# A change to a kernel

A Trainium2 kernel in raw Bass. Each change is traced through the code before it is run; then its result is given, and at the end why.

## The inputs

From the reference program:

~~~python
kernel_name = 'mk_decoder_postln_d1_seqx_r4_4ed880'
~~~

The reference program's inputs, by name, type and shape:

~~~text
x: float32 [4, 512, 512]
ctx_2048: float32 [4, 512, 512]
L0_attn_Wqkv: float32 [512, 1536]
L0_attn_bqkv: float32 [1536]
L0_attn_Wo: float32 [512, 512]
L0_attn_bo: float32 [512]
L0_xattn_w: float32 [512]
L0_xattn_u: float32 [512]
L0_ffn_gate_w: int32 [2048, 512]
L0_ffn_gate_scale: float32 [2048]
L0_ffn_up_w: int32 [2048, 512]
L0_ffn_up_scale: float32 [2048]
L0_ffn_down_w: int32 [512, 2048]
L0_ffn_down_scale: float32 [512]
~~~

## The kernel

This version passes the check below. Parts that the changes do not touch are left out, as marked.

~~~python
from contextlib import ExitStack
import concourse.bass as bass
from concourse import mybir
ALU = mybir.AluOpType
ACT = mybir.ActivationFunctionType
F32 = mybir.dt.float32
F16 = mybir.dt.float16
BF16 = mybir.dt.bfloat16
B, S, D, NH, HD, I = 4, 512, 512, 16, 32, 2048
P = 128
T = S // P
NG = B * T
NHG = 4 * NG
IT = I // P
WS = 64.0
SC = 1.0 / (float(HD) ** 0.5 * WS * WS)
EPS = 1e-5
EOFF = {0: 0, 1: 128, 2: 384, 3: 768}
FBANK = (0, 1, 2, 3, 4)
TRI = ((2,), (1, 3), (0,))
TOFF = {0: 0, 1: 512, 3: 896, 2: 1024}
TBASE = {0: 1024, 1: 512, 2: 0}
CHUNKS = ((0, 128), (512, 640), (1024, 1536), (128, 512), (640, 1024))
# ... lines 24 to 36 stand in the diff
    def __init__(self):
        self.order, self.slot, self.held_back, self.place = [], 0, [], {}
        self.bank, self.before, self.unfinished = {}, {}, set()
        self.owner = {k: None for k in range(8)}
        self.turns = {k: 0 for k in range(8)}
        self.n_units = 0
    def add(self, *piece):
        self.place[piece] = len(self.order)
        self.order.append(piece)
    def late(self, slots, task):
        self.held_back.append((self.slot + slots, task))
        self.held_back.sort(key=lambda x: x[0])
    def tick(self):
        self.slot += 1
        while self.held_back and self.held_back[0][0] <= self.slot:
            self.held_back.pop(0)[1]()
    def flush(self, until=None):
        while self.held_back and until not in self.place:
            self.held_back.pop(0)[1]()
    def unit(self, *piece, pool=GBANK):
        def emptied(k):
            last = self.owner[k]
            never = (2 if last in self.unfinished else 1) << 30
            return (self.place.get(EMPTIED[last[0]](*last[1:]), never) if last else -1, self.turns[k])
        k = min(pool, key=emptied)
        if self.owner[k]:
            self.flush(EMPTIED[self.owner[k][0]](*self.owner[k][1:]))
        self.n_units += 1
# ... lines 65 to 70 stand in the diff
    "later": lambda b: ("suf", b),
    "pv": lambda n: ("t2", n),
    "sv": lambda n: ("t1", n),
    "spread": lambda n, which: ("t3", n) if which else ("eb", n),
    "wo": lambda b, t: ("r1", b, t),
# ... lines 76 to 86 stand in the diff
    add, late, tick = tt.add, tt.late, tt.tick
    def qk_units(n):
        def part(kind, p):
            if p == 0:
                tt.unit("qk", n, kind)
                tt.unfinished.add(("qk", n, kind))
            add("qk", n, kind, p)
            if p == 2:
                tt.unfinished.discard(("qk", n, kind))
                late(1, lambda: add("high", n, kind))
                late(2, lambda: low(kind))
        def low(kind):
            add("low", n, kind)
            add("put", n, kind)
            if kind == "k":
                late(0, lambda: add("stack", n))
        return [lambda kind=kind, p=p: part(kind, p) for kind in "qk" for p in range(3)]
    def v_units(b):
        def part(t, p):
# ... lines 106 to 109 left out
            if p == 2:
                tt.unfinished.discard(("v", b, t))
                late(1, lambda: add("vtake", b, t))
                if t == T - 1:
                    late(4, later)
        def later():
            tt.unit("later", b)
            add("later", b)
            late(1, lambda: add("suf", b))
        return [lambda t=t, p=p: part(t, p) for t in range(T) for p in range(3)]
    def wo_units(b):
        def part(t, p):
            if p == 0:
                tt.flush(("ol", 4 * b + 3))
                tt.unit("wo", b, t)
                tt.unfinished.add(("wo", b, t))
            add("wo", b, t, p)
            if p == 2:
                tt.unfinished.discard(("wo", b, t))
                late(1, lambda: residual(t))
        def residual(t):
            add("r1", b, t)
            if t == T - 1:
                add("rstd", 0, b, 0, T)
                late(1, lambda: add("norm", 0, b, 0, T))
        return [lambda t=t, p=p: part(t, p) for t in range(T) for p in range(3)]
# ... lines 136 to 139 left out
        add("score", H, i)
    def weigh(H, i):
        add("weigh", H, i)
        late(2, lambda: add("exp", H, i))
    def turn(H, item):
# ... lines 145 to 151 stand in the diff
        if which == 0:
            late(1, lambda: add("eb", n))
    def normed(n, hold):
        def first():
            add("t1", n)
            add("t2", n)
        tt.unfinished.discard(("pv", n))
        late(2, first)
        return lambda: (late(1, lambda: add("t3", n)), late(1 + hold, lambda: add("oh", n)),
                        late(4 + hold, lambda: add("ol", n)))
    def wkv(b, c):
        def ek():
            if b or c:
                tt.flush(("divide", *divmod(T * b + c - 1, T), T - 1))
            add("ek", b, c)
        tt.flush(("norm", 0, b, 0, T))
        tt.unit("x1t", b, c)
        add("x1t", b, c)
        late(1, ek)
        late(2, lambda: add("scan_q", b, c))
        late(3, lambda: add("scan_p", b, c))
        for k in range(T):
            late(4 + k, lambda k=k: add("divide", b, c, k))
    def yt(b, t):
        def residual():
            add("r2", b, t)
            if t == T - 1:
                add("rstd", 1, b, 0, T)
                late(1, lambda: add("norm", 1, b, 0, T))
                if b + 1 < B:
                    add("load_ct", b + 1)
        tt.flush(("divide", b, T - 1, T - 1))
        tt.unit("yt", b, t)
        add("yt", b, t)
        late(3, residual)
    def x2t(b, c):
        tt.flush(("norm", 1, b, 0, T))
        tt.unit("x2t", b, c)
        add("x2t", b, c)
        add("x2h", b, c)
        add("x2l", b, c)
    def gu_parts(b, it, pools):
        def part(p):
            name = "gate" if p < 2 else "up"
            if p % 2 == 0:
                tt.unit(name, b, it, pool=pools[p // 2])
                tt.unfinished.add((name, b, it))
            add(name, b, it, p % 2)
            if p % 2:
# ... lines 201 to 207 stand in the diff
                add("hl", b, it)
        return [lambda p=p: part(p) for p in range(4)]
    def gu(b, it):
        for u in gu_parts(b, it, (FBANK, FBANK)):
            u()
    def y(b, t):
# ... lines 214 to 218 left out
        late(1, lambda: last(b, t))
# ... lines 220 to 232 left out
    tick()
    tick()
    add("split_w", 3)
    add("split_w", 4)
    for u in v_units(0):
        u()
        tick()
    for i in (3, 2, 1, 0):
        score(0, i)
        weigh(0, i)
        tick()
    extra = {}
    def at(n, slot, *piece):
        extra.setdefault((n, slot), []).append(piece)
    at(1, 1, "load_second")
    at(1, 6, "small")
    at(2, WOS, "split_wo")
    for k in range(T):
        at(3, 3, "load_f", "wu", k)
    for b in range(B):
        at(b + 1, 3, "load_rest", b)
# ... lines 254 to 273 stand in the diff
    rest = {}
    def finish(n, slot):
        g = (n + 1) % T
        s0 = NSLOT[g]
        if slot == s0:
# ... lines 279 to 282 left out
        if slot == s0 + SP2:
            spread(n, 1)
            rest[n]()
    for n in range(NG):
        b, g = divmod(n, T)
        qs = qk_units(n + 2) if n + 2 < NG else []
        if n == 0:
            todo = [(qk_units(1), 0, 6), (qs, 9, 16)]
        elif g == T - 1:
            vs = v_units(b + 1) if b + 1 < B else []
# ... lines 293 to 301 stand in the diff
            todo = [(wos[WCUT2:], W2, W3), (qs, QOFF, 16)]
        else:
            todo = [(qs, QOFF, 16)]
        per = [[] for _ in range(16)]
        for units, s0, s1 in todo:
            for k, u in enumerate(units):
                per[s0 + k * (s1 - s0) // len(units)].append(u)
        for slot in range(16):
            h, k = divmod(slot, 4)
            H = 4 * n + h
            tick()
            if H + 1 < NHG:
                score(H + 1, 3 - k)
            if n and slot == PVS:
                tt.unit("pv", n - 1)
                tt.unfinished.add(("pv", n - 1))
                add("pv", n - 1)
            if slot_turn[k] and H >= slot_turn[k][0]:
                turn(H - slot_turn[k][0], slot_turn[k][1])
            if H + 1 < NHG:
                weigh(H + 1, 3 - k)
            if n:
                finish(n - 1, slot)
            for u in per[slot]:
                u()
            for what, *a in extra.get((n, slot), ()):
# ... lines 328 to 334 left out
        late(1, lambda n=n: add("expand", n))
    for k in range(T):
        add("load_f", "wd", k)
    turn(NHG - 1, 2)
    tt.unit("pv", NG - 1)
    add("pv", NG - 1)
    spread(NG - 1, 0)
    tt.unit("sv", NG - 1)
    add("sv", NG - 1)
    rest[NG - 1] = normed(NG - 1, 0)
    tick()
    spread(NG - 1, 1)
# ... lines 347 to 384 stand in the diff
    def __init__(self, e):
        self.e, self.had = e, {}
    def wait_ge(self, sem, value):
        if self.had.get(id(sem), 0) < value:
            self.had[id(sem)] = value
            self.e.wait_ge(sem, value)
def decoder_layer(nc, xT, x, ctxT, wqkv, bqk, bv, wo, bo, wcol, ucol, gateT, gsc, upT, usc, downT, dsc,
                  cmask, ccnt, clt, out):
    with ExitStack() as ctx:
        build(nc, ctx, xT, x, ctxT, wqkv, bqk, bv, wo, bo, wcol, ucol, gateT, gsc, upT, usc, downT, dsc,
              cmask, ccnt, clt, out)
def build(nc, ctx, xT, x, ctxT, wqkv, bqk, bv, wo, bo, wcol, ucol, gateT, gsc, upT, usc, downT, dsc,
          cmask, ccnt, clt, out):
    def sb(stack, name, shape, dt):
        return stack.enter_context(nc.sbuf_tensor(name, shape, dt))
    wu = sb(ctx, "wu", [P, T, I], F16)
# ... lines 401 to 407 stand in the diff
    SUF = sb(ctx, "suf", [P, B, 16], F32)
    CNT, CLIP = sb(ctx, "cnt", [P, 16], F32), sb(ctx, "clip", [P, T], F32)
    BO = sb(ctx, "bo", [P, D], F32)
    DS = BO
    BQK, BV = sb(ctx, "bqk", [P, 8], F32), sb(ctx, "bv", [P, T], F32)
    WC, UC = sb(ctx, "wc", [P, T], F32), sb(ctx, "uc", [P, T], F32)
    EW, NMU, MU2 = sb(ctx, "ew", [P, T], F32), sb(ctx, "nmu", [P, T], F32), sb(ctx, "mu2", [P, T], F32)
    GS, US, GT, CC = (sb(ctx, n, [P, IT], F32) for n in ("gs", "us", "gt", "cc"))
    NT, HALF = sb(ctx, "nt", [P, 1], F32), sb(ctx, "half", [P, T], F32)
    NM, DEN, EM, D2 = (sb(ctx, n, [P, 4, 16], F32) for n in ("nm", "den", "em", "d2"))
    ST, MV = sb(ctx, "st", [P, 12, T, 6], F32), sb(ctx, "mv", [P, 12, T, 2], F32)
    VE, RS = sb(ctx, "ve", [P, 12, T], F32), sb(ctx, "rs", [P, 12, T], F32)
    with ExitStack() as a:
        wqh, wql = sb(a, "wqh", [P, T, 3 * D], F16), sb(a, "wql", [P, T, 3 * D], F16)
        QS, KS = sb(a, "qs", [P, 2, 4, S], F16), sb(a, "ks", [P, 2, 4, S], F16)
        XT = sb(a, "xt", [P, 2, S], F32)
        xh, xl = sb(a, "xh", [P, T, S], F16), sb(a, "xl", [P, T, S], F16)
        HILO = {"q": sb(a, "qhl", [P, 2, S], F16), "k": sb(a, "khl", [P, 2, S], F16)}
        VV = sb(a, "v", [P, 2, T, D], F32)
        EE = sb(a, "ee", [P, 7 * 1280], F32)
        RX, EX, EB = (sb(a, n, [P, S], F32) for n in ("rx", "ex", "eb"))
        oh, ol = sb(a, "oh", [P, T, S], F16), sb(a, "ol", [P, T, S], F16)
    with ExitStack() as f:
        wg = sb(f, "wg", [P, T, I], F16)
        RINGS = [(sb(f, f"th{k}", [P, S], F32), sb(f, f"hf{k}", [P, S], F32)) for k in (0, 1)]
        wd = sb(f, "wd", [P, IT, D], F16)
        x2h, x2l = sb(f, "x2h", [P, 2, T, S], F16), sb(f, "x2l", [P, 2, T, S], F16)
        HS = [(sb(f, f"hh{it}", [P, S], BF16), sb(f, f"hl{it}", [P, S], F16)) for it in range(IT)]
        sb(f, "pad1", [P, 15 * 256], F32)
        RINGS.append((sb(f, "th2", [P, S], F32), sb(f, "hf2", [P, S], F32)))
        YS = sb(f, "ys", [P, 2, D], F32)
    E = [EE[:, k * 1280:(k + 1) * 1280] for k in range(3)]
    ET = [EE[:, (k + 3) * 1280:(k + 4) * 1280] for k in range(4)]
    STG = EE[:, 0:T * 3 * D].rearrange("p (k n) -> p k n", k=T)
    PSB = ctx.enter_context(nc.psum_tensor("psb", [P, 8, 512], F32))
    SCR = nc.dram_tensor("parts", (NG, 2, 2, P, S), F16).ap()
# ... lines 444 to 446 left out
    WF = {"wu": (wu, upT), "wg": (wg, gateT), "wd": (wd, downT)}
    const_of = {"ident": (IDENT[:], cmask[:, S:S + P]), "mask": (MASK[:], cmask[:, 0:S]), "cnt": (CNT[:], ccnt[:, 0:16]),
                "clip": (CLIP[:], ccnt[:, 16:20]), "lt": (LT[:], clt), "bv": (BV[:], bv), "bo": (BO[:], bo),
                "wc": (WC[:], wcol), "uc": (UC[:], ucol), "gs": (GS[:], gsc), "us": (US[:], usc)}
    tt = timetable()
    bank, before = tt.bank, tt.before
    sems = {}
    def sem(name):
        if name not in sems:
            sems[name] = ctx.enter_context(nc.semaphore("s_" + name))
        return sems[name]
    count, done = {}, {}
    for name, *a in tt.order:
        if name in ("qk", "v", "wo", "gate", "up") and a[-1] != (1 if name in ("gate", "up") else 2):
            continue
        key = (name, a[0]) if name == "zero" else (name, "qk".index(a[1])) if name == "put" else name
        count[key] = count.get(key, 0) + 1
        a = a[:-1] if name in ("qk", "v", "wo", "gate", "up") else a
        done[(name, *a)] = count[key]
    def by(name, *a):
        return sem(name), done[(name, *a)]
# ... lines 468 to 475 left out
    def by_stack(n, kind):
        return sem(f"stack{kind}{n % 2}"), 64 * (n // 2 + 1)
    def by_norm(kind, b, t):
        return sem(f"norm{kind}"), 4 * b + t + 1
    def by_zero(name, k):
        return sem("zero_" + name), k + 1
# ... lines 482 to 488 left out
    def ring(b, it):
        z = b * IT + it
        return RINGS[z % 2 if z < EARLY else (z - EARLY) % 3]
    def ring_had(b, it):
        z = b * IT + it
        return max([k + 1 for k in range(z) if ring(0, k) is ring(b, it)], default=0)
    def parts_of(w):
        return [(c, a0, a1) for c, (a0, a1) in enumerate(CHUNKS) if a0 <= w < a1][0]
    def staged(b, k):
        return CT[:, k, :] if b == 0 and k >= 2 else XT[:, k % 2, :]
    block = ctx.enter_context(nc.Block())
    @block.tensor
    def _(e):
# ... lines 502 to 505 left out
        def qk(n, kind, p):
            b, g = divmod(n, T)
            c0 = (0 if kind == "q" else D) + g * P
            bk = bank["qk", n, kind]
# ... lines 510 to 515 left out
            for k in range(T):
                mm = e.matmul(PSB[:, bk, :], wt[:, k, c0:c0 + P], xt[:, k, :], start=(p == 0 and k == 0),
# ... lines 518 to 520 left out
        def v(b, t, p):
            bk = bank["v", b, t]
# ... lines 523 to 528 left out
            for k in range(T):
                mm = e.matmul(PSB[:, bk, :], xt[:, k, t * P:(t + 1) * P], wt[:, k, 2 * D:3 * D],
# ... lines 531 to 533 left out
        def later(b):
            bk = bank["later", b]
# ... lines 536 to 538 left out
            for g in range(T):
                for j in range(1, T):
                    mm = e.matmul(PSB[:, bk, 4 * g:4 * g + 4], VV[:, b % 2, j, g * P:(g + 1) * P],
                                  LT[:, P + 4 * j:P + 4 * j + 4], start=(j == 1), stop=(j == T - 1))
            mm.then_inc(sem("later"), 1)
        def score(H, i):
            n, h = divmod(H, 4)
            sl, w = n % 2, P * (i + 1)
            emptied(("score", H, i))
            pe.wait_ge(*by_stack(n, "q"))
            pe.wait_ge(*by_stack(n, "k"))
            e.matmul(PSB[:, bank["score", H, i], 0:w], QS[:, sl, h, i * P:(i + 1) * P], KS[:, sl, h, 0:w],
                     start=True, stop=True).then_inc(sem("score"), 1)
        def turn(H, item):
            bk, base = bank["turn", H, item], TBASE[item]
            blocks = [(j, i) for j in TRI[item] for i in range(j, T)]
            emptied(("turn", H, item))
            pe.wait_ge(*by("exp", H, min(i for _, i in blocks)))
            pe.wait_ge(*by_consts())
            for j, i in blocks:
                o = TOFF[j] - base + (i - j) * P
                mm = e.transpose(PSB[:, bk, o:o + P], E[H % 3][:, EOFF[i] + j * P:EOFF[i] + (j + 1) * P], IDENT[:])
            mm.then_inc(sem("turn"), 1)
        def pv(n):
            b, g = divmod(n, T)
# ... lines 564 to 569 stand in the diff
                    mm = e.matmul(PSB[32 * h:32 * h + 32, bk, j * P:S],
                                  VV[:, b % 2, j, g * P + 32 * h:g * P + 32 * h + 32],
                                  ET[h][:, TOFF[j]:TOFF[j] + (T - j) * P], start=(j == 0), stop=(j == T - 1))
            mm.then_inc(sem("pv"), 1)
        def sv(n):
            b, g = divmod(n, T)
# ... lines 576 to 578 left out
            for j in range(T):
                mm = e.matmul(PSB[:, bank["sv", n], j * P:(j + 1) * P], VV[:, b % 2, j, g * P:(g + 1) * P], LT[:, 0:P],
                              start=True, stop=True)
            mm.then_inc(sem("sv"), 1)
        def spread(n, which):
            emptied(("spread", n, which))
            pe.wait_ge(sem("rx" if which else "ex"), n + 1)
            src = RX if which else EX
            for i in range(T):
                mm = e.transpose(PSB[:, bank["spread", n, which], i * P:(i + 1) * P], src[:, i * P:(i + 1) * P], IDENT[:])
            mm.then_inc(sem(f"spread{which}"), 1)
        def wo_part(b, t, p):
            bk = bank["wo", b, t]
# ... lines 592 to 597 left out
            for k in range(T):
                mm = e.matmul(PSB[:, bk, :], ot[:, k, t * P:(t + 1) * P], wt[:, k, :], start=(p == 0 and k == 0),
# ... lines 600 to 602 left out
        def flip(name, b, k, src):
            for c in range(T):
                mm = e.transpose(PSB[:, bank[name, b, k], c * P:(c + 1) * P], src(c), IDENT[:])
            mm.then_inc(sem(name), 1)
        def gate_up(name, b, it, half):
            bk, wt, s = bank[name, b, it], wg if name == "gate" else wu, b % 2
            if half == 0:
# ... lines 610 to 612 left out
                pe.wait_ge(*by_zero("wg", T - 1))
                pe.wait_ge(*by_zero("wu", T - 1))
            for k in (2 * half, 2 * half + 1):
                for xt in (x2h, x2l):
                    mm = e.matmul(PSB[:, bk, :], wt[:, k, it * P:(it + 1) * P], xt[:, s, k, :],
                                  start=(k == 0 and xt is x2h), stop=(k == T - 1 and xt is x2l))
            if half:
                mm.then_inc(sem(name), 1)
# ... lines 621 to 628 stand in the diff
                mm = e.matmul(PSB[:, bk, :], HS[it][1][:, t * P:(t + 1) * P], wd[:, it, :], start=False,
                              stop=(it == IT - 1))
            mm.then_inc(sem("y"), 1)
        for name, *a in tt.order:
            if name == "qk":
# ... lines 634 to 640 left out
            elif name == "turn":
                turn(*a)
            elif name == "pv":
                pv(*a)
# ... lines 645 to 655 left out
            elif name == "yt":
                b, t = a
                emptied(("yt", b, t))
                pe.wait_ge(sem("y2"), 4 * b + 4)
                flip("yt", b, t, lambda c: CT[:, c, t * P:(t + 1) * P])
            elif name == "x2t":
                b, c = a
                emptied(("x2t", b, c))
                pe.wait_ge(*by_norm(1, b, T - 1))
                flip("x2t", b, c, lambda t: X[b][:, t, c * P:(c + 1) * P])
            elif name in ("gate", "up"):
# ... lines 667 to 670 left out
    def _(e):
# ... lines 672 to 678 left out
        def split_w(c):
            a0, a1 = CHUNKS[c]
            act.wait_ge(sem(f"w{c}"), 16)
            e.activation(wqh[:, :, a0:a1], STG[:, :, a0:a1], ACT.Copy, scale=WS).then_inc(sem("wh"), 1)
        def high(n, kind):
            col = BQK[:, T * "qk".index(kind) + n % T:T * "qk".index(kind) + n % T + 1]
# ... lines 685 to 688 left out
            e.activation(HILO[kind][:, 0, :], PSB[:, bank["qk", n, kind], :], ACT.Identity,
                         bias=col).then_inc(sem("high"), 1)
        def vtake(b, t):
            act.wait_ge(*by("v", b, t))
            if b >= 2:
                act.wait_ge(*by("pv", 4 * b - 5))
                act.wait_ge(*by("sv", 4 * b - 5))
            e.activation(VV[:, b % 2, t, :], PSB[:, bank["v", b, t], :], ACT.Copy,
                         scale=1.0 / WS).then_inc(sem("vtake"), 1)
        def exp(H, i):
            n, h = divmod(H, 4)
            col, dst = 4 * h + i, E[H % 3][:, EOFF[i]:EOFF[i] + P * (i + 1)]
            act.wait_ge(*by("weigh", H, i))
            e.activation(dst, dst, ACT.Exp, bias=NM[:, n % 4, col:col + 1], scale=-1.0,
                         accum_out=DEN[:, n % 4, col:col + 1]).then_inc(sem("exp"), 1)
        def et(H, item):
            n, h = divmod(H, 4)
            base, width = TBASE[item], P * sum(T - j for j in TRI[item])
            act.wait_ge(*by("turn", H, item))
            if n:
                act.wait_ge(*by("pv", n - 1))
            else:
                act.wait_ge(*by_split_w(len(CHUNKS) - 1))
            e.activation(ET[h][:, base:base + width], PSB[:, bank["turn", H, item], 0:width],
                         ACT.Copy).then_inc(sem("et"), 1)
        def emx(n):
            act.wait_ge(*by("weigh", 4 * n + 3, 0))
            act.wait_ge(sem("nt"), 1)
            e.activation(EM[:, n % 4, :], NM[:, n % 4, :], ACT.Exp, bias=NT[:, 0:1]).then_inc(sem("emx"), 1)
        def eb(n):
# ... lines 719 to 721 left out
            e.activation(EB[:], PSB[:, bank["spread", n, 0], :], ACT.Copy).then_inc(sem("eb"), 1)
        def o_high(n):
            b, g = divmod(n, T)
            act.wait_ge(*by("t3", n))
            if b:
                act.wait_ge(*by("wo", b - 1, T - 1))
            e.activation(oh[:, g, :], EB[:], ACT.Identity, bias=BV[:, g:g + 1]).then_inc(sem("oh"), 1)
# ... lines 729 to 743 stand in the diff
                act.wait_ge(*by("up", b - 2, IT - 1))
            if b == 0:
                act.wait_ge(*by("qk", NG - 1, "k"))
                act.wait_ge(*by("v", B - 1, T - 1))
            elif b == 1:
                act.wait_ge(*by_put(NG - 1, "q"))
                act.wait_ge(*by_put(NG - 1, "k"))
# ... lines 751 to 761 stand in the diff
                act.wait_ge(*by("y", b - 1, T - 1))
            elif it >= 4:
                act.wait_ge(*by("pv", NG - 1))
                act.wait_ge(*by("sv", NG - 1))
                act.wait_ge(*by("et", NHG - 1, 2))
            e.activation(HS[it][0][:], ring(b, it)[1][:], ACT.Copy).then_inc(sem("hh"), 1)
        for name, *a in tt.order:
# ... lines 769 to 778 left out
            elif name == "et":
                et(*a)
# ... lines 781 to 786 left out
            elif name == "split_wo":
                act.wait_ge(sem("wo_in"), 16)
                e.activation(woh[:], CT[:], ACT.Copy, scale=WS).then_inc(sem("woh"), 1)
            elif name == "small":
                act.wait_ge(*by_consts2())
                e.activation(EW[:], WC[:], ACT.Exp).then_inc(sem("ew"), 1)
            elif name == "ek":
                ek(*a)
            elif name == "x2h":
                x2_high(*a)
            elif name == "th":
                th(*a)
# ... lines 799 to 801 left out
    def _(e):
        dve = Waiting(e)
        def split_w(c):
            a0, a1 = CHUNKS[c]
            dve.wait_ge(sem("wh"), c + 1)
            for k in range(T):
                e.scalar_tensor_tensor(out=wql[:, k, a0:a1], in0=STG[:, k, a0:a1], scalar=WS, in1=wqh[:, k, a0:a1],
                                       op0=ALU.mult, op1=ALU.subtract).then_inc(sem("wl"), 1)
        def low(n, kind):
            col = BQK[:, T * "qk".index(kind) + n % T:T * "qk".index(kind) + n % T + 1]
            dve.wait_ge(*by("high", n, kind))
            e.scalar_tensor_tensor(out=HILO[kind][:, 1, :], in0=PSB[:, bank["qk", n, kind], :], scalar=col,
                                   in1=HILO[kind][:, 0, :], op0=ALU.add, op1=ALU.subtract).then_inc(sem("low"), 1)
        def weigh(H, i):
            n, h = divmod(H, 4)
            w, col = P * (i + 1), 4 * h + i
            dve.wait_ge(*by("score", H, i))
            dve.wait_ge(*by_consts())
            if H >= 3:
                dve.wait_ge(*by("turn", H - 3, 2))
            else:
                dve.wait_ge(*by_split_w(len(CHUNKS) - 1))
            e.tensor_tensor_reduce(E[H % 3][:, EOFF[i]:EOFF[i] + w], PSB[:, bank["score", H, i], 0:w],
                                   MASK[:, S - w:S], -SC, CLIP[:, i:i + 1], ALU.add, ALU.min,
                                   NM[:, n % 4, col:col + 1]).then_inc(sem("weigh"), 1)
# ... lines 827 to 832 stand in the diff
            dve.wait_ge(*by("eb", n))
            dve.wait_ge(*by("suf", b))
            for i in range(T):
                cut = slice(i * P, (i + 1) * P)
                op = e.scalar_tensor_tensor(out=EB[:, cut], in0=PSB[:, bank["sv", n], cut],
                                            scalar=SUF[:, b, 4 * g + i:4 * g + i + 1], in1=EB[:, cut], op0=ALU.add,
                                            op1=ALU.mult)
            op.then_inc(sem("t1"), 1)
            dve.wait_ge(*by("t1", n))
            dve.wait_ge(*by("pv", n))
            e.tensor_tensor(EB[:], PSB[:, bank["pv", n], :], EB[:], ALU.add).then_inc(sem("t2"), 1)
        def t3(n):
            dve.wait_ge(*by("t2", n))
            dve.wait_ge(sem("spread1"), n + 1)
            e.tensor_tensor(EB[:], EB[:], PSB[:, bank["spread", n, 1], :], ALU.mult).then_inc(sem("t3"), 1)
# ... lines 848 to 858 left out
        def r1(b, t):
            dve.wait_ge(*by("wo", b, t))
            dve.wait_ge(sem("xb"), 4 * b + t + 1)
            e.scalar_tensor_tensor(out=X[b][:, t, :], in0=PSB[:, bank["wo", b, t], :], scalar=1.0 / WS,
                                   in1=X[b][:, t, :], op0=ALU.mult, op1=ALU.add).then_inc(sem("r1"), 1)
            stats(0, b, t, "r1")
        def r2(b, t):
            dve.wait_ge(*by("yt", b, t))
            dve.wait_ge(*by_norm(0, b, t))
            e.tensor_tensor(X[b][:, t, :], PSB[:, bank["yt", b, t], :], X[b][:, t, :], ALU.add).then_inc(sem("r2"), 1)
# ... lines 869 to 873 left out
        def norm(kind, b, t0, t1):
            z = 4 * kind + b
            dve.wait_ge(*by("rstd", kind, b, t0, t1))
            for t in range(t0, t1):
                e.tensor_scalar(X[b][:, t, :], X[b][:, t, :], MV[:, z, t, 0:1], RS[:, z, t:t + 1], ALU.subtract,
                                ALU.mult).then_inc(sem(f"norm{kind}"), 1)
        def scan_q(b, c):
# ... lines 881 to 883 left out
            e.tensor_tensor(EKV[:], EK[:], CT[:, c, :], ALU.mult).then_inc(sem("ekv"), 1)
            dve.wait_ge(sem("ew"), 1)
            if z:
                dve.wait_ge(sem("den"), z)
            e.tensor_tensor_scan(QS_[:, 1:S + 1], EW[:, c:c + 1].broadcast_to([P, S]), EK[:], 0.0, ALU.mult,
                                 ALU.add).then_inc(sem("scan_q"), 1)
        def scan_p(b, c):
            z = T * b + c
            dve.wait_ge(sem("ekv"), z + 1)
            if z:
                dve.wait_ge(sem("num"), z)
            e.tensor_tensor_scan(PS[:, 1:S + 1], EW[:, c:c + 1].broadcast_to([P, S]), EKV[:], 0.0, ALU.mult,
                                 ALU.add).then_inc(sem("scan_p"), 1)
# ... lines 897 to 903 stand in the diff
            e.tensor_scalar(dst[:, k, :], dst[:, k, :], -128.0, None, ALU.add).then_inc(sem("zero_" + name), 1)
        def x2_low(b, c):
            s = b % 2
            dve.wait_ge(*by("x2h", b, c))
            e.scalar_tensor_tensor(out=x2l[:, s, c, :], in0=PSB[:, bank["x2t", b, c], :], scalar=WS, in1=x2h[:, s, c, :],
                                   op0=ALU.mult, op1=ALU.subtract).then_inc(sem("x2l"), 1)
        def aa(b, it):
            dve.wait_ge(*by("th", b, it))
            th = ring(b, it)[0]
            e.scalar_tensor_tensor(out=th[:], in0=th[:], scalar=1.0,
# ... lines 914 to 925 stand in the diff
            dve.wait_ge(*by("y", b, t))
            dve.wait_ge(*by("ol", NG - 1))
            dve.wait_ge(sem("ds"), 16)
            if j >= 2:
                dve.wait_ge(sem("r3"), j - 1)
            e.tensor_tensor(YS[:, j % 2, :], PSB[:, bank["y", b, t], :], DS[:], ALU.mult).then_inc(sem("yd"), 1)
        def r3(b, t):
            j = b * T + t
            dve.wait_ge(*by("yd", b, t))
            dve.wait_ge(*by("x2t", b, T - 1))
            e.tensor_tensor(X[b][:, t, :], YS[:, j % 2, :], X[b][:, t, :], ALU.add).then_inc(sem("r3"), 1)
            stats(2, b, t, "r3")
        for name, *a in tt.order:
            if name == "split_w":
                split_w(*a)
            elif name == "scale_bqk":
                dve.wait_ge(sem("bqk"), 16)
                e.tensor_scalar(BQK[:], BQK[:], WS, None, ALU.mult).then_inc(sem("scale_bqk"), 1)
            elif name == "low":
                low(*a)
            elif name == "suf":
                dve.wait_ge(*by("later", a[0]))
                e.tensor_copy(SUF[:, a[0], :], PSB[:, bank["later", a[0]], 0:16]).then_inc(sem("suf"), 1)
            elif name == "weigh":
# ... lines 950 to 955 stand in the diff
                t3(*a)
            elif name == "ol":
                o_low(*a)
            elif name == "split_wo":
                dve.wait_ge(sem("woh"), 1)
                for k in range(T):
                    e.scalar_tensor_tensor(out=wol[:, k, :], in0=CT[:, k, :], scalar=WS, in1=woh[:, k, :], op0=ALU.mult,
                                           op1=ALU.subtract).then_inc(sem("wol"), 1)
            elif name == "small":
                dve.wait_ge(*by_consts2())
# ... lines 966 to 971 stand in the diff
                r1(*a)
            elif name == "r2":
                r2(*a)
            elif name == "rstd":
# ... lines 976 to 984 left out
            elif name == "zero":
                zero(*a)
            elif name == "x2l":
                x2_low(*a)
            elif name == "aa":
                aa(*a)
# ... lines 991 to 997 left out
    def _(e):
# ... lines 999 to 1002 left out
        def emx(n):
# ... lines 1004 to 1006 left out
            e.tensor_tensor(D2[:, r, :], EM[:, r, :], CNT[:], ALU.mult).then_inc(sem("d2a"), 1)
# ... lines 1008 to 1010 left out
        def widened(src, n):
            v = src[:, n % 4, :].rearrange("p (h i) -> p i h", h=4)
            return v.unsqueeze(3).broadcast_to([P, T, 4, 32])
        def expand(n):
# ... lines 1015 to 1017 left out
            e.tensor_scalar(EX[:].rearrange("p (i h r) -> p i h r", i=T, h=4), widened(EM, n), 1.0, 0.0, ALU.mult,
# ... lines 1019 to 1022 left out
            e.tensor_scalar(RX[:].rearrange("p (i h r) -> p i h r", i=T, h=4), widened(D2, n), 1.0, 0.0, ALU.mult,
                            ALU.add).then_inc(sem("rx"), 1)
        def rstd(kind, b, t0, t1):
            z = 4 * kind + b
            pool.wait_ge(sem("ve"), done["rstd", kind, b, t0, t1])
            pool.wait_ge(sem("half"), 1)
            e.tensor_tensor(RS[:, z, t0:t1], VE[:, z, t0:t1], HALF[:, t0:t1], ALU.pow).then_inc(sem("rstd"), 1)
        def scan_q(b, c):
# ... lines 1031 to 1041 stand in the diff
            e.tensor_tensor(CT[:, c, :], CT[:, c, :], PS[:, 0:S], ALU.add).then_inc(sem("num"), 1)
        def divide(b, c, k):
            z = T * b + c
# ... lines 1045 to 1055 stand in the diff
                pool.wait_ge(*by("score", NHG - 1, 0))
            e.dma_start(dst[:, m * k:m * k + m, :],
                        src.rearrange("(k p) n -> p k n", p=P)[:, m * k:m * k + m, :]).then_inc(sem(f"{name}_in{k}"), 16)
        def hl(b, it):
            pool.wait_ge(*by("hh", b, it))
            e.tensor_tensor(HS[it][1][:], ring(b, it)[1][:], HS[it][0][:], ALU.subtract).then_inc(sem("hl"), 1)
        e.memset(NT[:], -10000.0).then_inc(sem("nt"), 1)
        for name, *a in tt.order:
# ... lines 1064 to 1075 left out
            elif name == "small":
                e.memset(HALF[:], -0.5).then_inc(sem("half"), 1)
                e.memset(PS[:, 0:1], 0.0).then_inc(sem("edge"), 1)
                e.memset(QS_[:, 0:1], 0.0).then_inc(sem("edge"), 1)
            elif name == "rstd":
# ... lines 1081 to 1087 stand in the diff
                scan_p(*a)
            elif name == "divide":
                divide(*a)
            elif name == "load_f":
                load_f(*a)
# ... lines 1093 to 1095 left out
    def _(e):
        sp = Waiting(e)
        def load_x(b, k):
# ... lines 1099 to 1102 left out
            e.dma_start(staged(b, k), xTk[k, :, b * S:(b + 1) * S]).then_inc(sem(f"xt{k}"), 16)
# ... lines 1104 to 1116 left out
        for name, *a in tt.order:
# ... lines 1118 to 1140 left out
            elif name == "load_second":
# ... lines 1142 to 1145 left out
                e.dma_start(CT[:], wo.rearrange("(k p) n -> p k n", p=P)).then_inc(sem("wo_in"), 16)
            elif name == "load_ct":
                b = a[0]
                if b:
                    sp.wait_ge(*by("yt", b - 1, T - 1))
                else:
                    sp.wait_ge(sem("wol"), T)
                e.dma_start(CT[:], ctxT.rearrange("(c p) t -> p c t", p=P)[:, :, b * S:(b + 1) * S]).then_inc(sem("ct"), 16)
            elif name == "load_ds":
                sp.wait_ge(sem("xb"), 4 * B)
# ... lines 1156 to 1160 left out
        sp.wait_ge(sem("out"), 16 * B * T)
def constants():
    import numpy as np
    s, t = np.arange(P), np.arange(P)[:, None]
    cmask = np.zeros((P, S + P), np.float32)
    cmask[:, S - P:S] = np.where(s > t, -1e30, 0.0)
    cmask[:, S:] = np.eye(P)
    ccnt = np.zeros((P, 20), np.float32)
    for i in range(T):
        masked = S - 1 - (P * i + np.arange(P))
# ... lines 1171 to 1178 left out
def kernel(x, ctx_2048, L0_attn_Wqkv, L0_attn_bqkv, L0_attn_Wo, L0_attn_bo, L0_xattn_w, L0_xattn_u,
# ... lines 1180 to 1187 left out
    x = np.asarray(x).reshape(B * S, D)
    bqkv = np.asarray(L0_attn_bqkv)
    cmask, ccnt, clt = constants()
    ins = {
        "xT": c(x.T), "x": c(x), "ctxT": c(np.asarray(ctx_2048).reshape(B * S, D).T),
# ... lines 1193 to 1195 left out
        "gateT": c(np.asarray(L0_ffn_gate_w).T), "gs": cols(L0_ffn_gate_scale, IT),
        "upT": c(np.asarray(L0_ffn_up_w).T), "us": cols(L0_ffn_up_scale, IT),
# ... lines 1198 to 1203 left out
    for name, a in ins.items():
        arrays[f"in_{name}"] = a
        args.append(nc.dram_tensor(f"in_{name}", a.shape, mybir.dt.from_np(a.dtype), kind="ExternalInput").ap())
    args.append(nc.dram_tensor("out_0", (B * S, D), F32, kind="ExternalOutput").ap())
    decoder_layer(nc, *args)
    r = run(nc, [arrays], core_ids=[0])
    return r.results[0]["out_0"].reshape(B, S, D)
~~~

## The check

Each version is built for the chip and then run in the instruction-level simulator with its race detector on. The run must end, and the outputs must be finite and agree with the reference within bounds. A version can fail by a data race, a semaphore race, a deadlock, NaN or inf, wrong values, a read of memory that it has not written, or a refusal by the build. The simulator fills memory that was never written with NaN and refuses most reads of bytes that still belong to an earlier tile. The race detector takes semaphore waits and drains, with what follows from them, as order. Queue order serves between TensorE's matmuls and transposes, except in the row-tile case below; on another engine it does not order a compute instruction's write after an earlier compute instruction's read, whatever the distance. It also counts as data races, when nothing orders them, two engines on one PSUM bank and 32-partition quadrant, reads included; two matmuls from different row tiles of one tiling mode into one bank and quadrant; and two Pool instructions in which different Q7 cores both read or both write the same 16 partitions, the cores being counted from each operand's start partition. A wait on an engine's compute instruction covers its earlier compute instructions. Most reads of SBUF or PSUM bytes last written under another tensor's name are refused, padding included.

## Change 1, to the kernel above

~~~diff
--- before.py
+++ after.py
@@ -24,13 +24,15 @@
 SBANK, TBANK, GBANK = (0, 1, 2), (3, 4), (5, 6, 7)
 CONSTS = ("ident", "mask", "cnt", "clip", "lt", "bv")
 CONSTS2 = ("bo", "wc", "uc", "gs", "us")
-X2IT, WOIT = (12, 13, 14, 15), 5
-WKV2, WKV3 = ((0, 4), (0, 11), (0, 14), (1, 1)), ((1, 8), (1, 12), (1, 15), (2, 2))
-YT2, YT3 = [(1, 4 + t) for t in range(4)], [(2, 6 + t) for t in range(4)]
-PVS, WKVS = 2, ((2, 6), (2, 15), (3, 4), (3, 10))
+PVS = 2
+WKV_AT = {(0, 0): (6, 6), (0, 1): (6, 14), (0, 2): (7, 6), (0, 3): (7, 13), (1, 0): (13, 4), (1, 1): (14, 4), (1, 2): (15, 2)}
+WKV_IN = {(1, 3): (0, 6), (2, 0): (0, 16), (2, 1): (0, 18), (2, 2): (1, 2), (2, 3): (1, 6), (3, 0): (1, 16),
+          (3, 1): (1, 18), (3, 2): (2, 2), (3, 3): (2, 6)}
+YT_IN, X2_IN, WO_IN, ZERO_IN = (10, 11, 12, 13), (16, 16, 17, 17), (6, 7, 8, 9), 7
+COPIES_ON_DVE = (0, 1, 2, 3, 4, 5, 8, 9, 10, 11, 12)
 VCUT, WCUT, WCUT2 = 12, 3, 12
 QOFF, V0, V1, U0, U1, U2, W0, W1, W2, W3 = 11, 2, 11, 3, 4, 13, 3, 12, 0, 6
-EARLY, E0, YTS, ZPS, WOS, X2S, WGS = 4, 6, 2, 2, 4, 6, 4
+EARLY, E0, YTS, ZPS, WOS, X2S, ZGS = 4, 9, 2, 2, 4, 6, 3
 XLOAD, XSPLIT = (14, 15, 18, 19), (1, 2, 5, 6)
 NSLOT, SP2, HOLD = (3, 1, 1, 1), 3, 11
 class Timetable:
@@ -65,6 +67,10 @@
         self.turns[k] = self.n_units
         self.bank[piece], self.before[piece], self.owner[k] = k, self.owner[k], piece
         return k
+def early(b, it):
+    return b == 0 and it < EARLY
+def on_dve(H, item):
+    return item == 0 and H // 4 in COPIES_ON_DVE
 EMPTIED = {
     "qk": lambda n, kind: ("low", n, kind),
     "v": lambda b, t: ("vtake", b, t),
@@ -76,11 +82,11 @@
     "x1t": lambda b, c: ("ek", b, c),
     "yt": lambda b, t: ("r2", b, t),
     "x2t": lambda b, c: ("x2l", b, c),
-    "gate": lambda b, it: ("aa", b, it),
+    "gate": lambda b, it: ("aa" if early(b, it) else "th", b, it),
     "up": lambda b, it: ("hf", b, it),
     "y": lambda b, t: ("yd", b, t),
     "score": lambda H, i: ("weigh", H, i),
-    "turn": lambda H, item: ("et", H, item),
+    "turn": lambda H, item: ("et2" if on_dve(H, item) else "et", H, item),
 }
 def timetable():
     tt = Timetable()
@@ -145,7 +151,7 @@
         tt.unit("turn", H, item, pool=TBANK[n_turn[0] % 2:][:1])
         n_turn[0] += 1
         add("turn", H, item)
-        late(0, lambda: add("et", H, item))
+        late(0, lambda: add("et2" if on_dve(H, item) else "et", H, item))
     def spread(n, which):
         tt.unit("spread", n, which)
         add("spread", n, which)
@@ -201,7 +207,8 @@
                 tt.unfinished.discard((name, b, it))
             if p == 1:
                 add("th", b, it)
-                add("aa", b, it)
+                if early(b, it):
+                    add("aa", b, it)
             if p == 3:
                 add("hf", b, it)
                 add("hh", b, it)
@@ -254,20 +261,18 @@
         at(b + 3, 8, "add_bo", b)
     for k in range(T):
         at(7, 4 * k + ZPS, "zero", "wu", k)
+    for piece, place in WKV_AT.items():
+        at(*place, "wkv", *piece)
+    for t in range(T):
+        at(8, YTS + (14 - YTS) * t // 3, "yt", 0, t)
     for b in range(B - 1):
-        m = 4 * (b + 1)
-        if b < B - 2:
-            for c, (g, slot) in enumerate(WKVS):
-                at(m + g, slot, "wkv", b, c)
-            for t in range(T):
-                at(m + 4, YTS + (14 - YTS) * t // 3, "yt", b, t)
         for k in range(T):
             at(4 * b + 1 + XLOAD[k] // 16, XLOAD[k] % 16, "load_x", b + 1, k)
             at(4 * b + 2, XSPLIT[k], "split_x", b + 1, k)
     for k in range(T):
-        at(NG - 2, WGS + 3 * k, "load_f", "wg", k)
+        at(NG - 2, X2S, "load_f", "wg", k)
         at(NG - 2, X2S + 3 * k, "x2t", 0, k)
-        at(NG - 1, k, "zero", "wg", k)
+        at(NG - 1, ZGS + 2 * k, "zero", "wg", k)
     at(8, 0, "load_ds")
     calls = {"wkv": wkv, "yt": yt, "x2t": x2t}
     slot_turn = ((1, 2), None, (0, 0), (0, 1))
@@ -293,9 +298,12 @@
             todo = [(vs[:VCUT], V0, V1), (qs, V1, 16)]
             if b == B - 1:
                 todo = [([u for it in range(EARLY) for u in gu_parts(0, it, (GBANK, GBANK))], E0, 16)]
+        elif b == B - 1:
+            wos = wo_units(b - 1) if g == 0 else wos
+            todo = ([(qs, 4, 10), (wos[:6], 10, 16)], [(wos[6:], 3, 11), (qs, 11, 16)], [])[g]
         elif g == 0:
             wos = wo_units(b - 1)
-            todo = [(vs[VCUT:], U0, U1), (qs, U1, U2), (wos[:WCUT], U2, 16)]
+            todo = [(qs, U1, U2), (wos[:WCUT], U2, 16)]
         elif g == 1 and b:
             todo = [(wos[WCUT:WCUT2], W0, W1), (qs, W1, 16)]
         elif g == 2 and b:
@@ -347,38 +355,30 @@
     rest[NG - 1]()
     tick()
     wo3 = wo_units(B - 1)
-    ffn = {}
-    for c in range(T):
-        ffn.setdefault(WKV2[c], []).append(lambda c=c: wkv(2, c))
-        ffn.setdefault(WKV3[c], []).append(lambda c=c: wkv(3, c))
-        ffn.setdefault(YT2[c], []).append(lambda c=c: yt(2, c))
-        ffn.setdefault(YT3[c], []).append(lambda c=c: yt(3, c))
-        for b in (1, 2, 3):
-            ffn.setdefault((b - 1, X2IT[c]), []).append(lambda b=b, c=c: x2t(b, c))
-    for it in range(EARLY, IT):
-        gu(0, it)
-        tick()
-        if it - WOIT in range(T):
-            for u in wo3[3 * (it - WOIT):][:3]:
+    beside = {}
+    for piece, place in WKV_IN.items():
+        beside.setdefault(place, []).append(lambda piece=piece: wkv(*piece))
+    for t in range(T):
+        beside.setdefault((0, WO_IN[t]), []).extend(wo3[3 * t:3 * t + 3])
+        for b in range(1, B):
+            beside.setdefault((b - 1, YT_IN[t]), []).append(lambda b=b, t=t: yt(b, t))
+            beside.setdefault((b - 1, X2_IN[t]), []).append(lambda b=b, t=t: x2t(b, t))
+    for b in range(B):
+        for it in range(0 if b else EARLY, IT):
+            gu(b, it)
+            tick()
+            if b == 0 and 0 <= it - ZERO_IN < IT // 2:
+                add("zero", "wd", 2 * (it - ZERO_IN))
+                add("zero", "wd", 2 * (it - ZERO_IN) + 1)
+            for u in beside.get((b, it), ()):
                 u()
-        if it >= 8:
-            add("zero", "wd", 2 * it - 16)
-            add("zero", "wd", 2 * it - 15)
-        for u in ffn.get((0, it), ()):
-            u()
-        tick()
-    for b in range(B):
-        if b:
-            for it in range(IT):
-                gu(b, it)
-                tick()
-                for u in ffn.get((b, it), ()):
-                    u()
-                tick()
+            tick()
         for t in range(T):
             y(b, t)
-            tick()
-            tick()
+            for u in beside.get((b, IT + t), ()):
+                u()
+            for _ in range(4):
+                tick()
     tt.flush()
     return tt
 class Waiting:
@@ -401,7 +401,9 @@
     woh, wol = sb(ctx, "woh", [P, T, D], F16), sb(ctx, "wol", [P, T, D], F16)
     X = [sb(ctx, f"x{b}", [P, T, D], F32) for b in range(B)]
     CT = sb(ctx, "ct", [P, T, S], F32)
-    EK, EK2, EKV = (sb(ctx, n, [P, S], F32) for n in ("ek", "ek2", "ekv"))
+    EK, EKV = (sb(ctx, n, [P, S], F32) for n in ("ek", "ekv"))
+    EK2S = [sb(ctx, f"ek2_{k}", [P, S], F32) for k in (0, 1)]
+    G2, C2 = (sb(ctx, n, [P, IT], F32) for n in ("g2", "c2"))
     PS, QS_ = sb(ctx, "ps", [P, S + 1], F32), sb(ctx, "qs_", [P, S + 1], F32)
     MASK, IDENT = sb(ctx, "mask", [P, S], F32), sb(ctx, "ident", [P, P], F32)
     LT = sb(ctx, "lt", [P, P + 16], F32)
@@ -564,6 +566,8 @@
             bk = bank["pv", n]
             emptied(("pv", n))
             pe.wait_ge(*by("et", 4 * n + 3, 2))
+            if on_dve(4 * n + 3, 0):
+                pe.wait_ge(*by("et2", 4 * n + 3, 0))
             pe.wait_ge(*by("vtake", b, T - 1))
             for j in range(T):
                 for h in range(4):
@@ -621,8 +625,8 @@
         def y(b, t):
             bk = bank["y", b, t]
             emptied(("y", b, t))
-            pe.wait_ge(*by_zero("wd", IT - 1))
             for it in range(IT):
+                pe.wait_ge(*by_zero("wd", it))
                 pe.wait_ge(*by("hh", b, it))
                 e.matmul(PSB[:, bk, :], HS[it][0][:, t * P:(t + 1) * P], wd[:, it, :], start=(it == 0), stop=False)
                 pe.wait_ge(*by("hl", b, it))
@@ -729,15 +733,15 @@
         def ek(b, c):
             z = T * b + c
             act.wait_ge(*by("x1t", b, c))
-            act.wait_ge(sem("small"), 4)
+            act.wait_ge(sem("small"), 6)
             if z:
                 act.wait_ge(sem("scan_q"), z)
                 act.wait_ge(sem("ekv"), z)
             src = PSB[:, bank["x1t", b, c], :]
             e.activation(EK[:], src, ACT.Exp, bias=NMU[:, c:c + 1]).then_inc(sem("ek1"), 1)
-            if z:
-                act.wait_ge(sem("y2"), z)
-            e.activation(EK2[:], src, ACT.Exp, bias=MU2[:, c:c + 1]).then_inc(sem("ek"), 1)
+            if z >= 2:
+                act.wait_ge(sem("y2"), z - 1)
+            e.activation(EK2S[z % 2][:], src, ACT.Exp, bias=MU2[:, c:c + 1]).then_inc(sem("ek"), 1)
         def x2_high(b, c):
             act.wait_ge(*by("x2t", b, c))
             if b >= 2:
@@ -751,11 +755,15 @@
             e.activation(x2h[:, b % 2, c, :], PSB[:, bank["x2t", b, c], :], ACT.Copy, scale=WS).then_inc(sem("x2h"), 1)
         def th(b, it):
             act.wait_ge(*by("gate", b, it))
-            act.wait_ge(sem("small"), 4)
+            act.wait_ge(sem("small"), 6)
             if ring_had(b, it):
                 act.wait_ge(sem("hf"), ring_had(b, it))
-            e.activation(ring(b, it)[0][:], PSB[:, bank["gate", b, it], :], ACT.Tanh,
-                         scale=GT[:, it:it + 1]).then_inc(sem("th"), 1)
+            if early(b, it):
+                e.activation(ring(b, it)[0][:], PSB[:, bank["gate", b, it], :], ACT.Tanh,
+                             scale=GT[:, it:it + 1]).then_inc(sem("th"), 1)
+            else:
+                e.activation(ring(b, it)[0][:], PSB[:, bank["gate", b, it], :], ACT.Silu,
+                             scale=G2[:, it:it + 1]).then_inc(sem("th"), 1)
         def hh(b, it):
             act.wait_ge(*by("hf", b, it))
             if b:
@@ -827,6 +835,13 @@
         def expand(n):
             dve.wait_ge(sem("d2"), n + 1)
             e.reciprocal(D2[:, n % 4, :], D2[:, n % 4, :]).then_inc(sem("rec"), 1)
+        def turned(H, item):
+            n, h = divmod(H, 4)
+            base, width = TBASE[item], P * sum(T - j for j in TRI[item])
+            dve.wait_ge(*by("turn", H, item))
+            if n:
+                dve.wait_ge(*by("pv", n - 1))
+            e.tensor_copy(ET[h][:, base:base + width], PSB[:, bank["turn", H, item], 0:width]).then_inc(sem("et2"), 1)
         def t1_t2(n):
             b, g = divmod(n, T)
             dve.wait_ge(*by("sv", n))
@@ -897,7 +912,7 @@
         def divide(b, c, k):
             cut = slice(k * P, (k + 1) * P)
             dve.wait_ge(sem("den"), T * b + c + 1)
-            e.reciprocal(EK2[:, cut], EK2[:, cut]).then_inc(sem("rcp"), 1)
+            e.reciprocal(EK2S[c % 2][:, cut], EK2S[c % 2][:, cut]).then_inc(sem("rcp"), 1)
         def zero(name, k):
             dst = WF[name][0]
             dve.wait_ge(sem(f"{name}_in{k * T // dst.shape[1]}"), 16)
@@ -914,12 +929,13 @@
                                    in1=PSB[:, bank["gate", b, it], :], op0=ALU.add,
                                    op1=ALU.mult).then_inc(sem("aa"), 1)
         def hf(b, it):
-            th, half = ring(b, it)
-            dve.wait_ge(*by("aa", b, it))
+            gated, half = ring(b, it)
+            col = (CC if early(b, it) else C2)[:, it:it + 1]
+            dve.wait_ge(*by("aa" if early(b, it) else "th", b, it))
             dve.wait_ge(*by("up", b, it))
             if ring_had(b, it):
                 dve.wait_ge(sem("hl"), ring_had(b, it))
-            e.scalar_tensor_tensor(out=half[:], in0=th[:], scalar=CC[:, it:it + 1],
+            e.scalar_tensor_tensor(out=half[:], in0=gated[:], scalar=col,
                                    in1=PSB[:, bank["up", b, it], :], op0=ALU.mult, op1=ALU.mult).then_inc(sem("hf"), 1)
         def yd(b, t):
             j = b * T + t
@@ -950,6 +966,8 @@
                 weigh(*a)
             elif name == "expand":
                 expand(*a)
+            elif name == "et2":
+                turned(*a)
             elif name == "t1":
                 t1_t2(*a)
             elif name == "t3":
@@ -966,6 +984,8 @@
                 e.tensor_scalar(NMU[:], UC[:], 0.0, -1.0, ALU.max, ALU.mult).then_inc(sem("small"), 1)
                 e.tensor_scalar(MU2[:], UC[:], 0.0, None, ALU.min).then_inc(sem("small"), 1)
                 e.tensor_scalar(GT[:], GS[:], 0.5 / WS, None, ALU.mult).then_inc(sem("small"), 1)
+                e.tensor_scalar(G2[:], GS[:], 1.0 / WS, None, ALU.mult).then_inc(sem("small"), 1)
+                e.tensor_scalar(C2[:], US[:], 1.0 / WS, None, ALU.mult).then_inc(sem("small"), 1)
                 e.scalar_tensor_tensor(out=CC[:], in0=GS[:], scalar=0.5 / (WS * WS), in1=US[:], op0=ALU.mult,
                                        op1=ALU.mult).then_inc(sem("small"), 1)
             elif name == "r1":
@@ -1031,11 +1051,11 @@
             z = T * b + c
             pool.wait_ge(sem("one"), z + 1)
             pool.wait_ge(sem("ekv"), z + 1)
-            e.tensor_tensor(CT[:, c, :], EK2[:], CT[:, c, :], ALU.mult).then_inc(sem("c2"), 1)
+            e.tensor_tensor(CT[:, c, :], EK2S[c % 2][:], CT[:, c, :], ALU.mult).then_inc(sem("c2"), 1)
             pool.wait_ge(sem("c2"), z + 1)
             pool.wait_ge(sem("scan_q"), z + 1)
             pool.wait_ge(sem("edge"), 2)
-            e.tensor_tensor(EK2[:], EK2[:], QS_[:, 0:S], ALU.add).then_inc(sem("den"), 1)
+            e.tensor_tensor(EK2S[c % 2][:], EK2S[c % 2][:], QS_[:, 0:S], ALU.add).then_inc(sem("den"), 1)
         def scan_p(b, c):
             z = T * b + c
             pool.wait_ge(sem("scan_p"), z + 1)
@@ -1045,11 +1065,12 @@
             if k == T - 1:
                 pool.wait_ge(sem("num"), z + 1)
                 pool.wait_ge(sem("rcp"), 4 * z + 4)
-                e.tensor_tensor(CT[:, c, :], CT[:, c, :], EK2[:], ALU.mult).then_inc(sem("y2"), 1)
+                e.tensor_tensor(CT[:, c, :], CT[:, c, :], EK2S[c % 2][:], ALU.mult).then_inc(sem("y2"), 1)
         def load_f(name, k):
             dst, src = WF[name]
             m = dst.shape[1] // T
             if name == "wg":
+                pool.wait_ge(*by_stack(NG - 1, "k"))
                 pool.wait_ge(*by("qk", NG - 1, "k"))
                 pool.wait_ge(*by("v", B - 1, T - 1))
             elif name == "wd":
@@ -1081,7 +1102,7 @@
                 rstd(*a)
             elif name == "ek":
                 pool.wait_ge(*by("ek", *a))
-                e.memset(EK2[:, 0:1], 1.0).then_inc(sem("one"), 1)
+                e.memset(EK2S[a[1] % 2][:, 0:1], 1.0).then_inc(sem("one"), 1)
             elif name == "scan_q":
                 scan_q(*a)
             elif name == "scan_p":
~~~

### Trace

1. Hunks in order.
 - Constants: new placement tables; E0 6→9, WGS dropped, ZGS=3 added, COPIES_ON_DVE added.
 - `early`, `on_dve`: helpers. EMPTIED: gate is freed by `th` past the early units, turn by `et2` on some heads.
 - `turn` and `gu_parts`: choose `et2`, and add `aa` only when early.
 - Extras: wkv placed by table; wg loads all at (14, 6); wg zeros at (15, 3+2k).
 - `todo`: new branch for b=3. Tail: loop rewritten with `beside`; wd zeros from it=7.
 - Buffers: EK2 becomes two tensors; G2, C2 [P,16] new.
 - PE: `pv` waits et2; `y` waits each wd zero.
 - ACT: `ek` uses the z%2 buffer, `th` uses Silu with G2, small≥6.
 - DVE: `turned`, `divide`, `hf` column, two more small ops.
 - Pool: EK2S throughout; wg load also waits by_stack.

2. Space. Growth is 2048 + 128 bytes. The permanent tensors, including wu 16384, woh/wol 8192, X 32768, CT 8192, EK/EKV/EK2S 8192 and PS/QS_ 4104, come to about 86,830 bytes with the small ones. The attention stack is 121 KiB (24+16+4+8+4+16+35+6+8) = 123,904; the FFN stack is 111 KiB and overlaps it. The sum is about 210,730, plus roughly 200 for alignment, below about 208 KiB. It fits.

3. Does small≥6 have six increments? NMU, MU2, GT, G2, C2, CC: six. It closes. CC also depends on nothing new.

4. EK2S parity. `ek` writes `EK2S[z % 2]` with z=4b+c; the others use c%2. Since T=4 is even, the two agree. Reuse at z waits `y2` ≥ z-1, and piece z-2 is the (z-1)th increment. For z=2 that is y2≥1, which is piece 0. The last reader of the buffer is that y2 multiply. It closes.

5. `turned` on DVE. For n=0 it has no by_split_w wait, while ET[0] columns 1024..1280 sit at EE 4864..5120, inside STG (0..6144). Can split reads still be running? `turn` waits `exp`, `exp` waits `weigh`, and `weigh` for H<3 waits `by_split_w(len(CHUNKS) - 1)`. H=3 comes later on the same DVE queue, behind those waits, and `turned` waits turn. It closes. For n≥1 it waits pv(n-1), the reader of ET. `pv` waits et2(4n+3, 0), which covers the earlier et2 of the block, and et for item 2. The source is one PSUM operand, fp32, going to SBUF: legal on DVE.

6. todo for b=3. n=12: qk(14) in slots 4..9 and wos[:6] in 10..15. n=13: wos[6:] in 3..10 and qk(15) in 11..15. n=14: empty. So qk(15) and its stack precede the wg load at (14, 6) in the list. The added pool wait is on work already listed. VCUT=12 leaves vs[12:] empty, so dropping it loses nothing.

7. Early FFN at n=15 (g=3, b=3). `todo = [([u for it in range(EARLY) for u in gu_parts(...)], E0, 16)]` holds 16 units, with s0=9 and s1=16. The slot of unit k is 9 + k*7//16: k=0,1,2 → 9; k=3,4 → 10; k=15 → 9+6=15. So in slot 9 the units of it=0 are p=0, p=1 and p=2.

8. What they add, in order: ("gate",0,0,0), ("gate",0,0,1), ("th",0,0), ("aa",0,0) since early(0,0) is true, then ("up",0,0,0). All are immediate `add` calls, not `late`.

9. Zeros of wg: `at(NG - 1, ZGS + 2 * k, "zero", "wg", k)` gives slots 3, 5, 7, 9. The k=3 zero belongs to slot 9. In the slot body, `for u in per[slot]: u()` comes first and `for what, *a in extra.get((n, slot), ())` second. So ("zero","wg",3) is listed after ("aa",0,0). The body of the extras loop is left out, but it cannot run before the loop header, which follows the units.

10. Does that order bind? PE, at gate half 0, executes under `if half == 0:` the line `pe.wait_ge(*by_zero("wg", T - 1))`, that is zero_wg ≥ 4, for every gate including (0,0). zero_wg reaches 4 only by the increment of `zero("wg", 3)`, since each of the four zeros adds one.

11. Who issues that zero? `zero` is defined in the vector function and called under `elif name == "zero"` while walking tt.order, so on DVE in list order. In front of it is `aa(0, 0)`, whose first line is `dve.wait_ge(*by("th", b, it))`. `th` on ACT starts with `act.wait_ge(*by("gate", b, it))`, and the gate semaphore is incremented by half 1 of gate(0,0) on PE, which sits behind the wait of step 10.

12. Cycle: DVE aa(0,0) → ACT th(0,0) → PE gate(0,0) → DVE zero(wg,3), which stands behind aa(0,0). The Trainium skill states that the VectorE queue is strict FIFO, and a blocked wait on its stream holds everything behind it. Could an earlier increment meet any link? gate and th count (0,0) as their first, so no. Before the change the zeros were in slots 0..3 and E0 was 6, so all four zeros preceded aa(0,0).

13. Could something displace the early units to a later slot? `tt.unit("gate", ...)` may flush held-back tasks, which adds work before the gate; extras are not held-back tasks, so the zero cannot be pulled forward. The cycle stands.

14. Remaining places. `y` waits zero wd per it; each it from 7 to 14 zeros two, sixteen by it=14, before y(0). `hf` with C2=us/64 and Silu(g·gs/64)·up replaces the tanh form consistently: 0.5·x·(1+tanh(x/2)) = silu(x). The non-early gate bank is released by `th`, its last reader, since `hf` reads only the ring, its column `col` and the up bank. The ring's SBUF input is rewritten by `th` only after `hf` of the previous holder. No fault is found in these.

15. Weighing. The buffer, parity and copy changes close. The schedule change places the fourth wg zero in the same slot as the first gate and aa, and the slot body lists units before extras. Every schedule meets the loop of three engines, because it is fixed by list order and by waits. No race in the printed changes is met before it. The forecast is a deadlock in the last attention block, once aa(0,0) is reached.

Verdict before the run: it deadlocks (chance of passing: 4 in 100).

### Result

The version deadlocked.

~~~text
DeadlockException: Deadlock detected!
simulate(): machine quiescent with 26 timeline(s) still parked — deadlock:
  core 0 I-3011: parked on SemWait { wait: SyncWait { sync_type: semaphore, id: 145, ant_name: Some("s_zero_wg"), wait_mode: sem_ge_imm, wait_value: Some(4), wait_reg: None }, receive_overhead_ns: 12 }
  core 0 I-6255: parked on SemWait { wait: SyncWait { sync_type: semaphore, id: 147, ant_name: Some("s_gate"), wait_mode: sem_ge_imm, wait_value: Some(1), wait_reg: None }, receive_overhead_ns: 8 }
  core 0 I-7839: parked on SemWait { wait: SyncWait { sync_type: semaphore, id: 151, ant_name: Some("s_th"), wait_mode: sem_ge_imm, wait_value: Some(1), wait_reg: None }, receive_overhead_ns: 7 }
[cut]
~~~

## Trying a fix

Steps 9 to 12 found this. I-3011 parks on `s_zero_wg` at 4, the wait before gate(0,0); I-6255 on `s_gate` at 1 is ACT's th(0,0); I-7839 on `s_th` at 1 is DVE's aa(0,0), with zero("wg", 3) behind it. The rest is cut.

~~~diff
--- before.py
+++ after.py
@@ -33,5 +33,5 @@
 VCUT, WCUT, WCUT2 = 12, 3, 12
 QOFF, V0, V1, U0, U1, U2, W0, W1, W2, W3 = 11, 2, 11, 3, 4, 13, 3, 12, 0, 6
-EARLY, E0, YTS, ZPS, WOS, X2S, ZGS = 4, 9, 2, 2, 4, 6, 3
+EARLY, E0, YTS, ZPS, WOS, X2S, ZGS = 4, 9, 2, 2, 4, 6, 2
 XLOAD, XSPLIT = (14, 15, 18, 19), (1, 2, 5, 6)
 NSLOT, SP2, HOLD = (3, 1, 1, 1), 3, 11
~~~

With ZGS = 2 the four zeros fall in slots 2, 4, 6 and 8, so the last is listed before the units of slot 9 and DVE reaches it before aa(0,0). They still follow the loads at (14, 6), whose waits rest on work listed earlier. No semaphore count, buffer or space total moves. The remaining risk is a fault after this point, in the rewritten tail, the Silu path or the alternating EK2S buffers, which the deadlock hid. Chance of passing: 83 in 100.

The patched version passed the check.

The pass confirms that with the fourth `zero("wg", k)` in slot 8 the run ends within bounds; the patched version was not run on a chip. The patch cures the fault and keeps every part of the change, moving only the four wg zeros one slot earlier. Starting the early units at `E0` = 10 would also put them behind slot 9. The rewritten tail, Silu path and `EK2S` buffers passed together; no run tested them alone.

## Why change 1 failed

The deciding rule is the code's list order together with its waits, and the strict FIFO queue that the Trainium skill gives for VectorE: a piece may not wait for work that needs a later piece of the same engine. Before the change, zeros in slots 0 to 3 and early units from slot 6 kept that order. A chip would hang as well, since the cycle lies in the program itself; not run.

The trace in hindsight. The forecast of the trace was right, and steps 7 to 12 decided it. Step 9 had the body of the extras loop left out, and step 10 had left-out lines around the zero wait; the message bears out that wait. The pass of the patched version, which keeps everything else, shows no fault in the simulator from `EK2S` parity, `turned`, `G2`/`C2` or the space sum, all of them run together.

To carry over. When placement constants move pieces in a static order list, compute the slot of each producer and consumer. A producer in a later slot is listed after its consumer; where both fall in one slot, read which loop emits first. In either case, follow the waits back to see whether an earlier piece on the same engine needs the later one.
